# A change to a kernel

A Trainium2 kernel in Tile. Each change is traced through the code before it is run; then its result is given, and at the end why.

## The reference

~~~python
import numpy as np
import jax
import jax.numpy as jnp
def _softmax(x, axis=-1):
    return jax.nn.softmax(x, axis=axis)
def _gelu(x):
    return jax.nn.gelu(x, approximate=True)
def _silu(x):
    return jax.nn.silu(x)
def _sigmoid(x):
    return jax.nn.sigmoid(x)
def _layernorm(x, axis=-1, eps=1e-05):
    m = jnp.mean(x, axis=axis, keepdims=True)
    v = jnp.var(x, axis=axis, keepdims=True)
    return (x - m) / jnp.sqrt(v + eps)
def _scatter_add(tgt, idx, src, axis=0):
    return tgt.at[idx].add(src)
def _segment_sum(src, seg, n):
    return jax.ops.segment_sum(src, seg, n)
kernel_name = 'mk_cond_resid_d1_seqx_r4_d7d879'
def setup_inputs(seed: int=0):
    np.random.seed(seed)
    _w = jnp.asarray
    def _rec_inputs():
        import jax
        import jax.numpy as jnp
        _rk = jax.random.key(seed)
        x = -0.0005207 + 1.001 * jax.random.normal(jax.random.fold_in(_rk, 1), (16, 256, 256), jnp.float32)
        _lenS = 256 - jax.random.randint(jax.random.fold_in(_rk, 7), (16,), 0, max(1, 256 // 4) + 1, jnp.int32)
        _lenS2 = 256 - jax.random.randint(jax.random.fold_in(_rk, 8), (16,), 0, max(1, 256 // 4) + 1, jnp.int32)
        fside_Bx8_0 = jax.random.uniform(jax.random.fold_in(_rk, 11), (16, 8), jnp.float32, 0.0, 0.556406)
        condB_sharedgateprob = jax.random.uniform(jax.random.fold_in(_rk, 12), (16,), jnp.float32, 0.0, 0.794948)
        return (x, fside_Bx8_0, condB_sharedgateprob)
    x, fside_Bx8_0, condB_sharedgateprob = _rec_inputs()
    def _L0_cond_setup():
        import jax, jax.numpy as jnp
        import numpy as np
        E, B, S, D, F = (8, 2, 256, 256, 1024)
        key = jax.random.key(seed)
        ks = jax.random.split(key, 9)
        sc_d = 1.0 / np.sqrt(D)
        sc_f = 1.0 / np.sqrt(F)
        hidden_states = jax.random.normal(ks[0], (B, S, D), dtype=jnp.float32)
        gating_probs = jax.nn.softmax(jax.random.normal(ks[1], (B, E), dtype=jnp.float32), axis=-1)
        shared_gate_prob = jax.nn.sigmoid(jax.random.normal(ks[2], (B, 1), dtype=jnp.float32))
        Wg = jax.random.normal(ks[3], (E, D, F), dtype=jnp.float32) * sc_d
        Wu = jax.random.normal(ks[4], (E, D, F), dtype=jnp.float32) * sc_d
        Wd = jax.random.normal(ks[5], (E, F, D), dtype=jnp.float32) * sc_f
        Sg = jax.random.normal(ks[6], (D, F), dtype=jnp.float32) * sc_d
        Su = jax.random.normal(ks[7], (D, F), dtype=jnp.float32) * sc_d
        Sd = jax.random.normal(ks[8], (F, D), dtype=jnp.float32) * sc_f
        return {'hidden_states': hidden_states, 'gating_probs': gating_probs, 'shared_gate_prob': shared_gate_prob, 'Wg': Wg, 'Wu': Wu, 'Wd': Wd, 'Sg': Sg, 'Su': Su, 'Sd': Sd}
    _L0_cond_all = _L0_cond_setup()
    _L0_cond_in = {k: v for k, v in _L0_cond_all.items() if k in ('Wg', 'Wu', 'Wd', 'Sg', 'Su', 'Sd')}
    del _L0_cond_all
    return {'x': x, 'fside_Bx8_0': fside_Bx8_0, 'condB_sharedgateprob': condB_sharedgateprob, 'L0_cond_Wg': _L0_cond_in['Wg'], 'L0_cond_Wu': _L0_cond_in['Wu'], 'L0_cond_Wd': _L0_cond_in['Wd'], 'L0_cond_Sg': _L0_cond_in['Sg'], 'L0_cond_Su': _L0_cond_in['Su'], 'L0_cond_Sd': _L0_cond_in['Sd']}
def reference(x, fside_Bx8_0, condB_sharedgateprob, L0_cond_Wg, L0_cond_Wu, L0_cond_Wd, L0_cond_Sg, L0_cond_Su, L0_cond_Sd):
    import jax
    import jax.numpy as jnp
    def _L0_cond_ref(hidden_states, gating_probs, shared_gate_prob, Wg, Wu, Wd, Sg, Su, Sd):
        import jax, jax.numpy as jnp
        import numpy as np
        E, B, S, D, F = (8, 2, 256, 256, 1024)
        h = hidden_states
        g = jnp.einsum('bsd,edf->ebsf', h, Wg)
        u = jnp.einsum('bsd,edf->ebsf', h, Wu)
        expert_outs = jnp.einsum('ebsf,efd->ebsd', jax.nn.silu(g) * u, Wd)
        expert_output = jnp.einsum('be,ebsd->bsd', gating_probs, expert_outs)
        shared = jnp.einsum('bsf,fd->bsd', jax.nn.silu(h @ Sg) * (h @ Su), Sd)
        sg = shared_gate_prob[:, :, None]
        return (1.0 - sg) * expert_output + sg * shared
    x = x + _L0_cond_ref(x, fside_Bx8_0, condB_sharedgateprob[:, None], L0_cond_Wg, L0_cond_Wu, L0_cond_Wd, L0_cond_Sg, L0_cond_Su, L0_cond_Sd)
    return x
_drawn_inputs = setup_inputs
def setup_inputs(seed=0):
    import zlib
    import numpy as np
    out = dict(_drawn_inputs(seed))
    spreads = {}
    factors = {}
    for name, (base, spread) in spreads.items():
        noise = np.random.default_rng([zlib.crc32(name.encode()), seed]).standard_normal(out[name].shape)
        drawn = base * np.exp(spread * noise) if base else spread * noise
        out[name] = jnp.asarray(drawn.astype(out[name].dtype))
    for name, factor in factors.items():
        out[name] = (out[name] * factor).astype(out[name].dtype)
    return out
~~~

## The kernel

This version passes the check below. Parts that the changes do not touch are left out, as marked.

~~~python
import heapq
from collections import deque
from contextlib import ExitStack
import concourse.bass as bass
import concourse.tile as tile
from concourse import mybir
from concourse.bass import ts
from concourse.masks import make_identity
from concourse._compat import with_exitstack
F32 = mybir.dt.float32
BF16 = mybir.dt.bfloat16
AF = mybir.ActivationFunctionType
ALU = mybir.AluOpType
P = 128
TB = 256
POINTS = (-1, 0, 1, 2)
PAIRS = ((0, 1), (0, 2), (1, 2), (0, 3), (1, 3), (2, 3))
RANK = {
    "first": 4, "q": 2.6, "dc": 2.45, "acc": 0.3, "g": -5.1, "cp": 1.6, "seed": -0.05, "s": -2.0,
    "lagx": 1.5, "sc": 6.1, "bank": (6.6, 7.1, 8.6, 15.9, 16.4, 16.9, 17.3), "ev": 0.55, "p": 1.8, "xc":
    0.7, "st": -3.8, "qa": -2.25, "da": 0.25, "ga": -3.25, "pace": 3, "m0": -0.6, "m1": 3.25, "xm": 0,
    "w": 16, "mp": 8, "m2": 1.5, "ml": 1.75, "lagw": 1.25, "wp": 0.05, "wq": 0.6, "wqa": 0, "wdc": 1.45,
    "ws": 1.0, "wseed": 0.2, "wxc": 1.7, "to": (-12, 6, -6, -19, -34), "back": (0, 72, -6, -33, 4, 80,
    20),
}
class Buf:
    def __init__(self, tag, name):
        self.tag, self.name = tag, name
        self.goes_to = tag
        self.users = 0
        self.tile = None
    def __getitem__(self, key):
        return self.tile[key]
class Op:
    def __init__(self, engine, length, lag, rank, emit, deps, new, uses):
        self.engine, self.length, self.lag, self.rank, self.emit = engine, length, lag, rank, emit
        self.new, self.uses = new, uses
        self.after = []
        self.kb = None
        self.port = False
        self.ahead = 0
        self.stream = 0 if engine == "PE" else None
        self.missing = 0
        for d in deps:
            if d is not None:
                d.after.append(self)
                self.missing += 1
class Plan:
    HOP = 0.25
    KB = 0.0035
    def __init__(self):
        self.ops = []
        self.slots = {}
        self.shifts = []
    def tag(self, tag, tiles):
        self.slots[tag] = deque(tiles)
    def shift(self, takes, gives):
        pile = [sum(len(tiles) for _, _, tiles in takes), gives]
        self.shifts += [(rank, tag, tiles, pile) for rank, tag, tiles in takes]
    def add(self, engine, length, rank, emit, deps=(), new=(), uses=(), lag=None, kb=None, port=False):
        lag = self.HOP if lag is None else lag
        op = Op(engine, length, lag, rank, emit, deps, list(new), list(uses))
        for b in [*op.new, *op.uses]:
            b.users += 1
        op.kb = kb
        op.port = port
        if engine == "PE" and op.new and op.new[0].tag == "dn" or "dn" in [b.tag for b in op.uses]:
            op.stream = 1 if engine == "PE" else None
        self.ops.append(op)
        return op
    def run(self):
# ... lines 72 to 76 left out
        at = {id(op): 0.0 for op in self.ops}
# ... lines 78 to 92 left out
        def leave(t):
            pile = leaving[id(t)]
            pile[0] -= 1
            del leaving[id(t)]
            if not pile[0]:
                for tag, tiles in pile[1]:
                    free[tag].extend(tiles)
        while left:
            while events and events[0][0] <= now + 1e-9:
                _, _, kind, op = heapq.heappop(events)
                if kind == 0:
                    heapq.heappush(ready[op.engine], (op.rank + op.ahead, serial[id(op)], op))
                elif kind == 1:
                    for b in [*op.new, *op.uses]:
                        b.users -= 1
# ... lines 108 to 112 left out
            for e in ready:
# ... lines 114 to 116 left out
                while ready[e]:
                    item = heapq.heappop(ready[e])
                    if e == "PE" and item[:2] != lines[item[2].stream][0]:
                        held.append(item)
                        continue
                    if all(free[b.tag] and turn[b.tag][0] is b for b in item[2].new) and all(
                        b.tile is not None for b in item[2].uses
                    ):
# ... lines 125 to 134 left out
                if e == "PE":
                    lines[took.stream].popleft()
                    while shifts and shifts[0][0] <= took.rank:
                        _, tag, tiles, pile = shifts.popleft()
                        for t in tiles:
# ... lines 140 to 160 left out
            if left:
                if not events:
                    raise RuntimeError("the plan has come to a stop")
                now = max(now, events[0][0])
        return order
# ... lines 166 to 179 left out
):
    nc = tc.nc
    B, S, D = x.shape
    E, _, F = Wg.shape
    NE = E + 1
    NG = B // 4
    NHALF = F // (4 * P)
    W = 12
    assert D == 2 * P and S == TB
    const = ctx.enter_context(tc.tile_pool(name="const", bufs=1))
    psum = ctx.enter_context(tc.tile_pool(name="psum", bufs=1, space=bass.MemoryType.PSUM))
    dram = ctx.enter_context(tc.tile_pool(name="dram", bufs=1, space=bass.MemoryType.DRAM))
    same_queue = mybir.DependencyInfo(mybir.DependencyClass.NoSync, mybir.DependencyReason.DATA)
    plan = Plan()
    add = plan.add
    def tags(tag, shape, n, pool=const):
        tiles = [pool.tile(shape, F32, tag=f"{tag}{i}", name=f"{tag}{i}") for i in range(n)]
        plan.tag(tag, tiles)
        return tiles
# ... lines 199 to 202 left out
    tags("T", [P, 2, TB], 0, psum)
    tags("xd", [P, 4, TB], 4)
    tags("xp", [P, 3, TB], 6)
    tags("wb", [P, 4, 2, P], 4)
    tags("wp", [P, 3, P], 16)
    tags("pq", [P, 4, TB], 8)
    tags("s", [P, 2, TB], 3)
    tags("sg", [P, 2, TB], 5)
    tags("h", [P, 2, TB], 10)
    tags("ev", [P, 4, 2 * TB], 2)
    tags("g", [P, TB], 0)
    tags("acc", [P, 8, TB], 0)
    tags("wd", [P, 2, 7, P], 0)
    tags("xio", [P, 2, D], 0)
    def parts(t, n, size):
        return [t[:, k * size : (k + 1) * size] for k in range(n)]
    def arena(name, n):
        return const.tile([P, n], F32, tag=name, name=name)
    def blocks(flat):
        return [v.rearrange("p (a t) -> p a t", t=TB) for v in flat]
    big = [arena(f"big{k}", 8 * TB) for k in range(3)]
    big_h = [blocks(parts(t, 4, 2 * TB)) for t in big]
    big_acc = [t.rearrange("p (a t) -> p a t", t=TB) for t in big]
    big_ev = [t.rearrange("p (a t) -> p a t", t=2 * TB) for t in big]
    low = [arena(f"low{k}", 14 * P) for k in range(2)]
    low_wd = [t.rearrange("p (f n q) -> p f n q", f=2, n=7) for t in low]
    low_wp = [[v.rearrange("p (n q) -> p n q", q=P) for v in parts(t, n, 3 * P)] for t, n in zip(low, (4, 2))]
    low_g = [parts(low[0], 7, TB)[6:], parts(low[1], 7, TB)[4:]]
    side = arena("side", 8 * TB)
    side_xio = blocks(parts(side, 4, 2 * TB))
    side_wb = [v.rearrange("p (c n q) -> p c n q", c=4, n=2) for v in parts(side, 2, 8 * P)]
    plan.slots["h"].extend([*big_h[0], *big_h[1], *big_h[2]])
    plan.slots["wd"].append(low_wd[0])
    plan.slots["wp"].extend(low_wp[1])
    plan.slots["g"].extend(low_g[1])
    plan.slots["xio"].extend(side_xio)
    MM = 0.433
    TR = 0.16
    def dve(n, stt=False):
        return (0.2 if stt else 0.12) + n * 0.00112
    def act(n):
        return 0.13 + n * 0.0009
    def pool(n):
        return 0.17 + n * 0.00215
    ident = const.tile([P, P], F32, tag="ident", name="ident")
    make_identity(nc, ident)
    zero = const.tile([P, 2 * TB], BF16, tag="zero", name="zero")
    nc.vector.memset(zero, 0.0)
    none = const.tile([P, 1], F32, tag="none", name="none")
    nc.scalar.activation(none, zero[:, 0:1], AF.Silu)
    p_bc = const.tile([P, B, E], F32, tag="p_bc", name="p_bc")
    coef = const.tile([P, NE, B], F32, tag="coef", name="coef")
    oms = const.tile([P, B], F32, tag="oms", name="oms")
    nc.gpsimd.dma_start(
        p_bc.rearrange("p b e -> p (b e)"),
        probs.rearrange("b e -> (b e)")[None, :].broadcast_to([P, B * E]),
    )
    nc.gpsimd.dma_start(coef[:, E, :], shared_prob[None, :].broadcast_to([P, B]))
    def make_coef():
        nc.vector.tensor_scalar(oms, coef[:, E, :], -1.0, 1.0, ALU.mult, ALU.add)
        nc.vector.tensor_tensor(
            coef[:, 0:E, :],
            p_bc.rearrange("p b e -> p e b"),
            oms.rearrange("p (o b) -> p o b", o=1).broadcast_to([P, E, B]),
            ALU.mult,
        )
    coef_op = add("DVE", 0.8, -2, make_coef)
    for n in range(9):
        nc.tensor.matmul(
            banks[n % 3].rearrange("p a t -> p (a t)"), zero[:, 0:P], zero, start=True, stop=True
        )
    def load(rank, dst, src, kb, deps=(), new=(), uses=(), late=0, engine="SP"):
        queue = {"SP": nc.sync, "ACT": nc.scalar}[engine]
        return add(
            engine, 0.5, rank, lambda: queue.dma_start(dst(), src), deps, new, uses, lag=2.2 + late, kb=kb
        )
    def tt(engine, rank, o, a, b, op, n, deps, new=(), uses=(), port=True):
        eng, length = (nc.vector, dve(n)) if engine == "DVE" else (nc.gpsimd, pool(n))
        return add(engine, length, rank, lambda: eng.tensor_tensor(o(), a(), b(), op), deps, new, uses, port=port)
    def stt(rank, o, a, c, b, op, n, deps, new=(), uses=(), port=True):
        return add(
            "DVE", dve(n, port is False), rank,
            lambda: nc.vector.scalar_tensor_tensor(o(), a(), c() if callable(c) else c, b(), ALU.mult, op),
            deps, new, uses, port=port,
        )
    def sources(e):
        return (Wg[e], Wu[e], Wd[e]) if e < E else (Sg, Su, Sd)
    down_w, down_wop = {}, {}
    base, baseop = {}, {}
    pair, pairop = {}, {}
    def load_base(m, e, half, rank, ranks=None):
        b = Buf("wb", f"wb_{m}_{e}_{half}")
        src = [
            sources(e)[m][ts(part, P), ts(half, 4 * P)].rearrange("p (c q) -> p c q", q=P)
            for part in range(2)
        ] if m < 2 else None
        late = 0 if rank < 0 else 8
        ru, rv = ranks or (rank, rank)
        if m == 2:
            rows = sources(e)[2][ts(half, 4 * P), :].rearrange("(c p) (k q) -> p c k q", p=P, q=P)
        engine = "ACT" if ranks and m == 0 else "SP"
        if m == 2:
            u = v = load(ru, lambda: b.tile, rows, 512, [], [b], late=late)
        else:
            u = load(ru, lambda: b[:, :, 0, :], src[0], 256, [], [b], late=late, engine=engine)
            v = load(rv, lambda: b[:, :, 1, :], src[1], 256, [], [], [b], late=late)
        ops = []
        for i, t in enumerate(POINTS):
            r, x_ = (lambda i=i: b[:, i, 1, :]), (lambda i=i: b[:, i, 0, :])
            if t == 0:
                op = v
            elif abs(t) == 1:
                op = tt("POOL", rank + 1, r, r, x_, ALU.add if t > 0 else ALU.subtract, P, [u, v], uses=[b])
            else:
                op = stt(rank + 1, r, x_, float(t), r, ALU.add, P, [u, v], uses=[b])
            ops.append(op)
        base[m, e, half], baseop[m, e, half] = b, (u, ops)
    def make_pair(m, e, half, k, rank):
        i, j = PAIRS[k]
        d = POINTS[j] - POINTS[i]
        w, (u, rops) = base[m, e, half], baseop[m, e, half]
        b = Buf("wp", f"wp_{m}_{e}_{half}_{k}")
        r = tt(
            "POOL", rank, lambda: b[:, 0, :], lambda: w[:, j, 1, :], lambda: w[:, i, 1, :], ALU.subtract, P,
            [rops[i], rops[j]], [b], [w],
        )
        def rr():
            return b[:, 0:1, :].broadcast_to([P, 2, P])
        def uu():
            return w[:, i : j + 1 : j - i, 0, :]
        if d == 1:
            o = tt("POOL", rank, lambda: b[:, 1:3, :], rr, uu, ALU.subtract, 2 * P, [r, u], [], [b, w])
        elif e == half == 0:
            o = add(
                "ACT", act(2 * P), rank, lambda: nc.scalar.mul(b[:, 1:3, :], uu(), float(d)), [r, u], uses=[b, w]
            )
            o = tt("POOL", rank, lambda: b[:, 1:3, :], rr, lambda: b[:, 1:3, :], ALU.subtract, 2 * P, [o], [], [b])
        else:
            o = stt(rank, lambda: b[:, 1:3, :], uu, -float(d), rr, ALU.add, 2 * P, [r, u], [], [b, w])
        pair[m, e, half, k], pairop[m, e, half, k] = b, o
    def load_raw(ranks):
        b = Buf("wb", "wb_raw")
        ops = [
            load(
                ranks[m], lambda m=m: b[:, :, m, :],
                sources(0)[m][ts(1, P), 0 : 4 * P].rearrange("p (c q) -> p c q", q=P), 256,
                [], [b] if m == 0 else [], [b] if m else [], engine=("SP", "ACT")[m],
            )
            for m in range(2)
        ]
        return b, ops
    def load_down(e, half, rank):
        b = Buf("wd", f"wd_{e}_{half}")
        s = sources(e)[2][ts(half, 4 * P), :].rearrange("(f c p) (k q) -> p f c k q", c=2, p=P, k=2)
        ops = {
            n: load(rank, lambda n=n: b[:, :, n, :], s[:, :, c, k, :], 128, [], [b] if n == 0 else [], [] if n == 0 else [b], late=8)
            for n, (c, k) in enumerate(((0, 0), (1, 0), (1, 1), (0, 1)))
        }
        def sub(o, a, c, deps):
            return tt(
                "POOL", rank + 1, lambda: b[:, :, o, :], lambda: b[:, :, a, :], lambda: b[:, :, c, :],
                ALU.subtract, 2 * P, deps, uses=[b],
            )
        t1 = sub(4, 3, 0, [ops[3], ops[0]])
        t2 = sub(5, 2, 4, [t1, ops[2]])
        t3 = sub(3, 2, 3, [t1, ops[2]])
        t4 = sub(6, 5, 1, [t2, ops[1]])
        place = {1: (0, ops[0]), 2: (1, ops[1]), 3: (2, ops[2]), 4: (6, t4), 5: (4, t1), 6: (5, t2), 7: (3, t3)}
        down_w[e, half], down_wop[e, half] = b, place
    def load_rows(e, half, rank):
        b = Buf("xd", f"wr_{e}_{half}")
        s = sources(e)[2][ts(half, 4 * P), :].rearrange("(c p) d -> p c d", p=P)
        def rows():
            return b.tile
        return rows, b, load(rank, rows, s, 512, [], [b])
    xd, xdop, xp, xpop = {}, {}, {}, {}
    kept, keptop = {}, {}
    def keep(key, shape, b, buf, deps, rank, kb):
        d = dram.tile(shape, F32, tag=f"keep_{key}", name=f"keep_{key}")
        kept[key] = d
        keptop[key] = add(
            "SP", 0.5, rank, lambda: nc.sync.dma_start(d, b[:, :, :]), deps, uses=[buf], lag=2.2, kb=kb
        )
    class Slice:
        def __init__(self, buf, n):
            self.buf, self.n = buf, n
        def __getitem__(self, key):
            flat = self.buf.tile.rearrange("p a t -> p (a t)")[:, ts(self.n, 3 * TB)]
            return flat.rearrange("p (a t) -> p a t", a=3)[key]
    def make_xd(g, a, rank, load_rank, sum_rank):
        b = Buf("xd", f"xd_{g}_{a}")
        done = {}
        for n in range(2):
# ... lines 396 to 401 left out
            def transposes(pt=pt, xin=xin):
                for k in range(2):
                    for h in range(2):
                        nc.tensor.transpose(pt[:, k, ts(h, P)], xin[:, h, ts(k, P)], ident)
            rank_n = rank + n / 2
            tr = add("PE", 4 * TR, rank_n, transposes, [ld], [pt], [xin])
            y = add(
                "ACT", act(TB), rank_n, lambda n=n, pt=pt: nc.scalar.copy(b[:, 2 + n, :], pt[:, 1, :]), [tr],
                [b] if n == 0 else [], [pt] if n == 0 else [pt, b],
            )
            if t == 0:
                o = add(
                    "ACT", act(TB), rank_n, lambda n=n, pt=pt: nc.scalar.copy(b[:, n, :], pt[:, 0, :]), [tr, y],
                    [], [pt, b],
                )
            else:
                o = stt(
                    sum_rank, lambda n=n: b[:, n, :], lambda n=n: b[:, 2 + n, :], -float(t),
                    lambda pt=pt: pt[:, 0, :], ALU.add, TB, [tr, y], [], [pt, b], False,
                )
# ... lines 422 to 425 left out
    def make_raw(a, rank, load_rank):
        b = Buf("pq", f"raw_{a}")
        done = []
        for n in range(2):
# ... lines 430 to 434 left out
            def transposes(pt=pt, xin=xin):
                for k in range(2):
                    for h in range(2):
                        nc.tensor.transpose(pt[:, k, ts(h, P)], xin[:, h, ts(k, P)], ident)
            tr = add("PE", 4 * TR, rank, transposes, [ld], [pt], [xin])
            def copy(n=n, pt=pt):
                nc.scalar.copy(b[:, n : n + 3 : 2, :], pt[:, :, :])
            done.append(
                add(
                    "ACT", act(2 * TB), rank, copy, [tr],
                    [b] if n == 0 else [], [pt] if n == 0 else [pt, b],
                )
            )
        raw[a] = (b, done)
    def sum_raw(a, rank, after):
        b, copies = raw[a]
        done = {}
        for n in range(2):
# ... lines 453 to 455 left out
            if t:
                o = stt(
                    rank, lambda n=n: b[:, n, :], lambda n=n: b[:, 2 + n, :], -float(t),
                    lambda n=n: b[:, n, :], ALU.add, TB, [*copies, *after], [], [b],
                )
# ... lines 461 to 463 left out
    aside = {}
    def make_xp(g, k, rank, put_aside=False):
        i, j = PAIRS[k]
        d = POINTS[j] - POINTS[i]
        (bi, yi), (bj, yj) = xdop[g, i // 2][i], xdop[g, j // 2][j]
        ti, tj = xd[g, i // 2], xd[g, j // 2]
        if put_aside:
            new = k % 2 == 0
            buf = aside[g, k // 2] = Buf("ev", f"aside_{g}_{k}") if new else aside[g, k // 2]
            b = Slice(buf, k % 2)
        else:
            new = True
            buf = b = Buf("xp", f"xp_{g}_{k}")
        src = [ti] if ti is tj else [ti, tj]
        s = tt(
            "DVE", rank, lambda: b[:, 0, :], lambda: ti[:, i % 2, :], lambda: tj[:, j % 2, :], ALU.add, TB,
            [bi, bj], [buf] if new else [], src if new else [buf, *src],
        )
        if d != 1:
            s = add("ACT", act(TB), rank, lambda: nc.scalar.mul(b[:, 0, :], b[:, 0, :], 1.0 / d), [s], uses=[buf])
        n7 = stt(
            rank, lambda: b[:, 1, :], lambda: tj[:, 2 + j % 2, :], -1.0, lambda: b[:, 0, :], ALU.subtract, TB,
            [s, yj], uses=[buf, tj],
        )
        n6 = tt(
            "POOL", rank, lambda: b[:, 2, :], lambda: ti[:, 2 + i % 2, :], lambda: b[:, 0, :], ALU.subtract, TB,
            [s, yi], uses=[buf, ti],
        )
        if not put_aside:
            xp[g, k], xpop[g, k] = b, (s, n7, n6)
        keep(f"p_{g}_{k}", [P, 3, TB], b, buf, [s, n7, n6], rank + 2, 384)
    def load_xd(g, a, rank):
        b = Buf("xd", f"xd_{g}_{a}_{rank}")
        op = load(rank, lambda: b.tile, kept[f"d_{g}_{a}"], 512, [keptop[f"d_{g}_{a}"]], [b])
        xd[g, a] = b
        xdop[g, a] = {2 * a: (op, op), 2 * a + 1: (op, op)}
    def load_xp(g, k, rank):
        b = Buf("xp", f"xp_{g}_{k}_{rank}")
        op = load(rank, lambda: b.tile, kept[f"p_{g}_{k}"], 384, [keptop[f"p_{g}_{k}"]], [b])
        xp[g, k], xpop[g, k] = b, (op, op, op)
    FIRST, LAST = RANK["first"], NE * NHALF * NG - RANK["w"]
    def star(n):
        return FIRST <= n < LAST
    def mm(length, rank, o, w, mv, start, stop, onto, deps, new=(), uses=()):
        return add(
            "PE", length, rank,
            lambda: nc.tensor.matmul(o(), w(), mv(), start=start, stop=stop, skip_group_check=onto),
            deps, new, uses,
        )
    hidden = {}
    def diagonal(n, m, unit, a, rank, pq, consume):
        e, half, g = unit
# ... lines 516 to 518 left out
        bank = Buf("D", f"D_{name}")
# ... lines 520 to 522 left out
        for h, i in enumerate((2 * a + 1, 2 * a)):
            ps.append(
                mm(
                    MM, rank + 1 / 8 + h / 100, lambda h=h: bank[:, h, :], lambda i=i: w[:, i, 0, :],
                    lambda i=i: xb[:, i % 2, :], h == 0, True, h == 1, [u, xo[i][0], *ps],
                    [bank] if h == 0 else [], [w, xb] if h == 0 else [w, xb, bank],
                )
            )
        sp = add(
            "ACT", act(2 * TB), rank + (RANK["p"] if star(n) else RANK["wp"] if n >= LAST else 0.3),
            lambda: nc.scalar.copy(p_[:, 2 - 2 * a : 4 - 2 * a, :], bank[:, :, :]), ps,
            [p_] if new else [], [bank] if new else [bank, p_],
        )
        for h, i in enumerate((2 * a + 1, 2 * a)):
            qs.append(
                mm(
                    MM, rank + 9 / 8 + h / 100, lambda h=h: bank[:, h, :], lambda i=i: w[:, i, 1, :],
                    lambda i=i: xb[:, 2 + i % 2, :], False, True, True, [rops[i], xo[i][1], sp],
                    [], [w, xb, bank],
# ... lines 542 to 544 left out
        for h, i in enumerate((2 * a + 1, 2 * a)):
            first = new and h == 0
            ops[i] = tt(
                "DVE", rank + (RANK["q"] if star(n) else RANK["wq"] if n >= LAST else 0.6), lambda i=i: q_[:, i, :], lambda h=h: bank[:, h, :],
                lambda i=i: p_[:, 3 - i, :], ALU.subtract, TB, [*qs, *ops.values()],
                [q_] if first else [], [bank, p_] if first else [bank, p_, q_], False,
            )
            ops[i].ahead = RANK["qa"] if star(n) else RANK["wqa"] if n >= LAST else 0
        consume(bank, [*ops.values()], rank + (RANK["dc"] if star(n) else RANK["wdc"] if n >= LAST else 0.7), [(2 * a + 1, 2 * a + 1), (2 * a, 2 * a)])
        return ops
    def offdiagonal(n, unit, k, rank, pqs, pqops, consume):
        e, half, g = unit
        i, j = PAIRS[k]
        xb, xo = xp[g, k], xpop[g, k]
        mb = Buf("M", f"M_{n}_{k}")
        m1 = []
        for m in range(2):
            w, wo = pair[m, e, half, k], pairop[m, e, half, k]
            m1.append(
                mm(
                    MM, rank + m / 100, lambda m=m: mb[:, m, :], lambda w=w: w[:, 0, :], lambda: xb[:, 0, :],
                    m == 0, True, m == 1, [wo, xo[0], *m1], [mb] if m == 0 else [], [w, xb] if m == 0 else [w, xb, mb],
                )
            )
        for m in range(2):
            w, wo = pair[m, e, half, k], pairop[m, e, half, k]
            p_, q_ = pqs[m]
            s, xbank = Buf("s", f"s_{m}_{n}_{k}"), Buf("X", f"X_{m}_{n}_{k}")
            so = tt(
                "POOL", rank + m - (RANK["s"] if star(n) else RANK["ws"]), lambda s=s: s[:, :, :], lambda q_=q_: q_[:, i : j + 1 : j - i, :],
                lambda p_=p_: p_[:, 3 - j : 4 - i : j - i, :], ALU.subtract, 2 * TB, [pqops[m][i], pqops[m][j]],
# ... lines 576 to 591 left out
    LAGX = RANK["lagx"]
    def offdiagonal_w(n, m, unit, k, rank, pq, pqops, consume):
        e, half, g = unit
# ... lines 595 to 605 left out
        m1 = mm(
            MM, rank, lambda: mb[:, 0, :], lambda: w[:, 0, :], lambda: xb[:, 0, :], True, True, False,
            [wo, xo[0]], [mb], [w, xb],
        )
        seed = tt(
            "DVE", rank + 0.2, lambda: xbank[:, :, :],
            lambda: mb[:, 0:1, :].broadcast_to([P, 2, TB]), lambda: s[:, :, :], ALU.add, 2 * TB,
            [so, m1], [xbank], [mb, s], False,
        )
# ... lines 615 to 624 left out
        e, half, g = unit
        r0 = W * n
# ... lines 627 to 634 left out
        def gate(key):
            def consume(bank, deps, rank, _):
                b = Buf("sg", f"sg_{n}_{key}")
                op = add(
                    "ACT", act(2 * TB), rank,
                    lambda: nc.scalar.activation(b[:, :, :], bank[:, :, :], AF.Silu), deps, [b], [bank],
                )
                sgs[key] = (b, op)
            return consume
# ... lines 644 to 669 left out
                    def view(k, xb=xb):
                        return xb.tile[:, 2 * k : 2 * k + 2, :]
# ... lines 672 to 698 left out
    def unit_up(n, unit):
        e, half, g = unit
        r0 = W * n
        sgs, hb = {}, {}
        acc = Buf("acc", f"acc_{n}")
        state = {"acc": [], "new": True}
        pairs = {}
        def scale(b, h, block, rank, deps):
            return add(
                "ACT", act(TB), rank,
                lambda: nc.scalar.mul(b[:, h, :], b[:, h, :], coef[:, e, 4 * g + block : 4 * g + block + 1]),
                [*deps, coef_op], uses=[b],
            )
# ... lines 712 to 728 left out
        def acc_pair(k, rank, x, deps, uses, port):
            i, j = PAIRS[k]
            def view():
                a = acc[:, 3 - j, :]
                return bass.AP(a.tensor, a.offset, [*a.ap[:1], [(1 + i + j) * TB, 2], [(j - i) * TB, 2], [1, TB]])
            def twice():
                a = x()
                return bass.AP(a.tensor, a.offset, [*a.ap[:1], [0, 2], [TB, 2], [1, TB]])
# ... lines 737 to 757 left out
        def sum_pair(k, rank, b, x, deps, uses, port):
            gb = Buf("g", f"g_{n}_{k}")
            op = tt("DVE", rank, lambda: gb[:, :], x, lambda: b[:, 1, :], ALU.add, TB, deps, [gb], [b, *uses], port)
            pairs[k] = (gb, op)
# ... lines 762 to 798 left out
    total = {g: [dram.tile([P, k, 2 * TB], F32, tag=f"total_{g}_{k}", name=f"total_{g}_{k}") for k in (4, 3)] for g in range(NG)}
    totalop = {}
    ORDER = (1, 4, 2, 5, 7, 6, 3)
    DN = [1 + 5 / 8, 2 + 1 / 8, 2 + 5 / 8, 3 + 5 / 8, 4 + 5 / 8, 5 + 1 / 8, 5 + 5 / 8, 6 + 5 / 8, 7 + 5 / 8, 8 + 1 / 8, 8 + 5 / 8, 9 + 5 / 8, 10 + 5 / 8, 11 + 1 / 8]
    def unit_down_w(n, unit, hb, hops, pieces=None):
        e, half, g = unit
        r0 = W * (n + 1)
        ops_, bufs = {}, {}
        for f in range(2):
            a = {(row, c): hb[f, row, c] for row in range(2) for c in range(2)}
            o = {key: list(hops[f, key[0], key[1]].values()) for key in a}
            def sum_(engine, r, out_, x_, y_, op, deps, new):
                return tt(
                    engine, r0 + r, lambda: out_[:, :, :], lambda: x_[:, :, :], lambda: y_[:, :, :], op, 2 * TB,
                    deps, [out_] if new else [], [x_, y_] if new else [x_, y_] if out_ in (x_, y_) else [x_, y_, out_],
                )
# ... lines 815 to 822 left out
        ev, evops = None, []
        for i, k in enumerate(ORDER):
# ... lines 825 to 857 left out
            if i in (3, 6):
                first = e == 0 and half == 0
                k = (4, 3)[part]
                def store(ev=ev, part=part, first=first, k=k):
                    if first:
                        nc.gpsimd.dma_start(total[g][part], ev[:, 0:k, :])
                    else:
                        nc.gpsimd.dma_start(total[g][part], ev[:, 0:k, :], accum_op=ALU.add)
# ... lines 866 to 869 left out
        def __init__(self, buf, n):
            self.buf, self.n = buf, n
        def __getitem__(self, key):
            return self.buf.tile[:, 2 * self.n : 2 * self.n + 2, :][key]
    SIZES = (3, 3, 3, 4)
    star_total = {
        g: [dram.tile([P, k, 2 * TB], F32, tag=f"star_{g}_{a}", name=f"star_{g}_{a}") for a, k in enumerate(SIZES)]
        for g in range(NG)
    }
    starop = {}
    def unit_down(n, unit, hb, pairs, acc, state):
        e, half, g = unit
        r0 = W * n
        work = []
        for k, (i, j) in enumerate(PAIRS):
            w, wo = pair[2, e, half, k], pairop[2, e, half, k]
            gb, go = pairs[k]
            hbuf, h, ho = hb[i, j]
            lo = [ho, hb[j, i][2]]
            work.append((lambda w=w: w[:, 0, :], wo, lambda gb=gb: gb[:, :], [go], [w, gb]))
            work.append((lambda w=w: w[:, 1, :], wo, lambda hbuf=hbuf: hbuf[:, 1, :], lo, [w, hbuf]))
            work.append((lambda w=w: w[:, 2, :], wo, lambda hbuf=hbuf: hbuf[:, 0, :], lo, [w, hbuf]))
        w, (u, rops) = base[2, e, half], baseop[2, e, half]
        for at in range(8):
            i, part = (3 - at, 0) if at < 4 else (at - 4, 1)
            work.append(
                (lambda i=i, part=part: w[:, i, part, :], rops[i] if part else u, lambda at=at: acc[:, at, :],
                 state["acc"], [w, acc])
            )
        ev, evops = None, []
        for b in range(13):
            part, at = (b // 3, b % 3) if b < 9 else (3, b - 9)
            rank = r0 + (BANK[b % 3] + 4 * (b // 3) if b < 9 else BANK[b - 6])
            bank = Buf("dn", f"dn_{n}_{b}")
            ops = []
            for h in range(2):
                wv, wo, mv, mo, bufs = work[2 * b + h]
                ops.append(
                    mm(
                        MM, rank + h / 100, lambda bank=bank, h=h: bank[:, h, :], wv, mv, h == 0, True, h == 1,
                        [wo, *mo, *ops], [bank] if h == 0 else [], bufs if h == 0 else [*bufs, bank],
                    )
                )
            if at == 0:
                ev, evops = Buf("ev", f"ev_{n}_{part}"), []
            evops.append(
                add(
                    "ACT", act(2 * TB), rank + RANK["ev"],
                    lambda ev=ev, at=at, bank=bank: nc.scalar.copy(
                        ev[:, at, :], bank.tile.rearrange("p a t -> p (a t)")
                    ),
                    ops, [ev] if at == 0 else [], [bank] if at == 0 else [bank, ev],
                )
            )
            k = SIZES[part]
            if at == k - 1:
                first = n < NG + FIRST
                def store(ev=ev, part=part, first=first, k=k):
                    if first:
                        nc.gpsimd.dma_start(star_total[g][part], ev[:, 0:k, :])
                    else:
                        nc.gpsimd.dma_start(star_total[g][part], ev[:, 0:k, :], accum_op=ALU.add)
                starop[g, part] = add(
                    "POOL", 0.9, rank + 0.4, store, [*evops, starop.get((g, part))], uses=[ev],
                    lag=3.0, kb=256 * k * (1 if first else 1.8),
                )
    BANK = RANK["bank"]
    def load_sums(g, rank):
        b = Buf("acc", f"by_{g}")
        def view(at, n=1):
            flat = b.tile
            return flat[:, at : at + n, :] if n > 1 else flat[:, at, :]
        op = load(rank, lambda: b.tile.rearrange("p (a c) t -> p a (c t)", c=2), star_total[g][3], 1024, [starop[g, 3]], [b], late=2)
        return view, b, [op]
    def merge(g, rank):
        start = len(plan.ops)
        view, by, ops = load_sums(g, rank - 2.5)
        for k, (i, j) in enumerate(PAIRS):
# ... lines 948 to 950 left out
            def tv(at, n=1, t=t):
                return t.tile.rearrange("p a b c -> p (a b c)")[:, at * TB : (at + n) * TB]
            part, at = k // 2, k % 2
            src = star_total[g][part].rearrange("p a t -> p (a t)")[:, ts(at, 3 * TB)]
            ld = load(
                r - RANK["ml"], lambda tv=tv: tv(0, 3), src, 384, [starop[g, part]], [t], late=2,
            )
            cp = add(
                "ACT", act(2 * TB), r, lambda bank=bank, tv=tv: nc.scalar.copy(bank.tile.rearrange("p a t -> p (a t)"), tv(1, 2)),
                [ld], [bank], [t],
            )
            y = [
                tt(
                    "DVE", r, lambda at=at: view(4 + at), lambda at=at: view(4 + at), lambda h=h, bank=bank: bank[:, h, :], op, TB,
                    [cp, *ops], [], [by, bank], False,
                )
                for at, h, op in ((i, 1, ALU.add), (j, 0, ALU.subtract))
            ]
            c = tt(
                "DVE", r, lambda tv=tv: tv(0), lambda tv=tv: tv(0), lambda bank=bank: bank[:, 0, :], ALU.subtract, TB,
                [cp], [], [t, bank], False,
            )
            c = tt(
                "DVE", r, lambda bank=bank: bank[:, 0, :], lambda tv=tv: tv(0), lambda bank=bank: bank[:, 1, :],
                ALU.subtract, TB, [c, *y], [], [t, bank], False,
            )
            z = stt(
                r, lambda i=i, j=j: by.tile[:, 3 - j : 4 - i : j - i, :], lambda bank=bank: bank[:, 0:1, :].broadcast_to([P, 2, TB]),
                -1.0 / d, lambda i=i, j=j: by.tile[:, 3 - j : 4 - i : j - i, :], ALU.add, 2 * TB, [c, *ops], [], [by, bank], False,
            )
            ops = [*y, z]
        for i, t in enumerate(POINTS):
            if t:
                ops = [
                    stt(r, lambda i=i: view(4 + i), lambda i=i: view(3 - i), float(t), lambda i=i: view(4 + i), ALU.add, TB, ops, [], [by]),
                    *ops,
                ]
        for o in plan.ops[start:]:
            if o.engine in ("DVE", "POOL", "ACT"):
                o.ahead = RANK["mp"]
        neg = add(
            "ACT", act(2 * TB), r, lambda: nc.scalar.mul(view(1, 3)[:, 0:3:2, :], view(1, 3)[:, 0:3:2, :], -1.0), ops, [], [by]
        )
        dif = tt(
            "DVE", r, lambda: view(4, 3)[:, 0:3:2, :], lambda: view(4, 3)[:, 0:3:2, :], lambda: view(5, 3)[:, 0:3:2, :],
            ALU.subtract, 2 * TB, ops, [], [by],
# ... lines 997 to 999 left out
        ):
            def store(part=part, slot=slot, src=src):
                o = total[g][part][:, slot, :].rearrange("p (a t) -> p a t", a=2)
                nc.gpsimd.dma_start(o, view(src[0], 3)[:, 2::-2, :] if src[1] else view(src[0], 3)[:, 0:3:2, :], accum_op=ALU.add)
            totalop[g, part] = add(
                "POOL", 0.9, r, store, [*deps, totalop[g, part]], uses=[by], lag=3.0, kb=256 * 1.8
            )
    PACE = RANK["pace"]
    class Part:
        def __init__(self, buf, n):
            self.buf, self.n = buf, n
        def __getitem__(self, key):
            return self.buf.tile[:, 2 * self.n : 2 * self.n + 2, :][key]
# ... lines 1013 to 1019 left out
            def view(b=b, at=at, n=n):
                flat = b.tile
                if n == 2:
                    flat = flat.rearrange("p a b c -> p (a b c)")
                else:
                    flat = flat.rearrange("p a b -> p (a b)")
                return flat[:, ts(at, 2 * TB)]
# ... lines 1027 to 1032 left out
    IN_W = [("wb", 0, 2), ("wb", 1, 2), ("wb", 0, 2), ("wb", 1, 2), ("wd", 0, 2), ("wd", 1, 2), ("wd", 2, 2)]
    IN_EV = [("ev", i % 4, 1) for i in range(7)]
    def finish(g, pieces, rank, out_rank, store_it=True):
# ... lines 1036 to 1038 left out
        def comb(o, a, c, op):
            r = tt(
                "POOL" if o in (2, 3, 4) else "DVE", rank, m[o][0], m[a][0], m[c][0], op, 2 * TB,
                [*seen[o], seen[a][0], seen[c][0]],
                uses=list({id(m[q][1]): m[q][1] for q in (o, a, c)}.values()),
            )
            for k in (a, c):
                seen[k].append(r)
            seen[o] = [r]
            return r
# ... lines 1049 to 1058 left out
        for row in range(2):
            for bp in range(2):
# ... lines 1061 to 1063 left out
                xin = Part(spare[bp], row) if store_it else Part(Buf("xio", f"xr_{g}_{blk}"), 0)
                second = store_it and row
                ld = load(
                    rank - 1, lambda xin=xin: xin[:, :, :], view, 256, [],
# ... lines 1068 to 1070 left out
                def transposes(pt=pt, row=row, bp=bp):
                    for h in range(2):
                        for k in range(2):
                            v = m[res[row, k][0]][0]()
                            nc.tensor.transpose(
                                pt[:, h, ts(k, P)], v[:, bp * TB + h * P : bp * TB + (h + 1) * P], ident
                            )
# ... lines 1078 to 1081 left out
                )
                o = tt(
                    "DVE", r + 0.2, lambda xin=xin: xin[:, :, :], lambda pt=pt: pt[:, :, :],
                    lambda xin=xin: xin[:, :, :], ALU.add, 2 * TB, [tr, ld], [], [pt, xin.buf], False,
# ... lines 1086 to 1093 left out
    def last_down(n, unit, hb, hops, rows, basis):
        e, half, g = unit
        r0 = W * (n + 1) + 1
        view, w, wo = rows
        for step, (blk, h) in enumerate((blk, h) for blk in (0, 3, 1, 2) for h in range(2)):
            bp, row = divmod(blk, 2)
            xin, ready = basis[blk]
            bank = Buf("X", f"ld_{blk}_{h}")
            last = None
            for c in range(4):
                t = hb[c // 2, row, c % 2]
                last = mm(
                    MM, r0 + step + c / 5, lambda bank=bank: bank[:, 0, :],
                    lambda t=t, bp=bp, h=h: t[:, bp, ts(h, P)], lambda c=c: view()[:, c, :],
                    c == 0, c == 3, False, [wo, hops[c // 2, row, c % 2][bp], last],
                    [bank] if c == 0 else [], [w, t] if c == 0 else [w, t, bank],
                )
            o = tt(
                "DVE", r0 + step, lambda xin=xin, h=h: xin[:, h, :], lambda bank=bank: bank[:, 0, :],
                lambda xin=xin, h=h: xin[:, h, :], ALU.add, TB, [last, ready], [], [bank, xin.buf], False,
            )
            add(
                "SP", 0.6, r0 + step,
                lambda xin=xin, h=h, blk=blk: nc.sync.dma_start(out[4 * g + blk, ts(h, P), :], xin[:, h, :]),
                [o], uses=[xin.buf], lag=2.2, kb=128,
            )
    units = [(e, half, g) for e in range(NE) for half in range(NHALF) for g in range(NG)]
    end = len(units) - 1
    for n, unit in enumerate(units):
        e, half, g = unit
        r0 = W * n
        if n == 0:
            make_raw(0, -14, -20)
            load_base(0, e, half, -16, (-20, -16))
            first_raw = load_raw((-19, -17.5))
            load_base(1, e, half, -15, (-18, -15))
            make_raw(1, -5.5, -17)
        elif g == 0:
            for m in range(2):
                load_base(m, e, half, r0 - W + 3 * m - 8)
        if g == 0:
            for k in range(len(PAIRS)):
                for m in range(2):
                    make_pair(m, e, half, k, r0 + 2 * k + m - (8 if n else -4))
            if not star(n):
                load_down(e, half, r0 + W - 8)
            else:
                load_base(2, e, half, r0 - 3)
                for k in range(len(PAIRS)):
                    make_pair(2, e, half, k, r0 + 2 * k + 1)
        if n == end:
            rows = load_rows(e, half, r0 - 2)
        if n == 1:
            for a in range(2):
                make_xd(g, a, -3.4 + 2 * a, -14, -3 + 2 * a)
            for k in range(len(PAIRS)):
                make_xp(g, k, 5 + k)
            for a in range(2):
                make_xd(2, a, 3.2 + 2 * a, -13, 5 + 2 * a)
            for k in range(len(PAIRS)):
                make_xp(2, k, 11 + k / 2, True)
        elif n == 3:
            for a in range(2):
                make_xd(g, a, r0 - W + 6 * a - 4, r0 - W + 6 * a - 6, r0 - W + 6 * a - 7)
            for k in range(len(PAIRS)):
                make_xp(g, k, r0 + 2 * k - 5)
        elif n == 4:
            for a in range(2):
                load_xd(g, a, r0 - W + 6 * a - 4)
            for k in range(len(PAIRS)):
                make_xp(g, k, r0 + 2 * k - 5)
        elif n:
            if n > 2:
                for a in range(2):
                    load_xd(g, a, r0 - W + 6 * a - 4)
            for k in range(len(PAIRS)):
                load_xp(g, k, r0 + 2 * k - 5)
        if n == end:
            basis = finish(g, load_pieces(g, IN_W, r0 - 2 * W + 1), r0 - 2 * W + 4, r0 - 2 * W + 10.3, False)
        if star(n):
            unit_down(n, unit, *unit_up(n, unit))
            continue
        for k in range(NG):
            if n == LAST + int(RANK["m0"] + RANK["m1"] * k + RANK["m2"]):
                merge(k, W * (LAST + RANK["m0"] + RANK["m1"] * k))
        hb, hops = unit_up_w(n, unit)
        if n == end:
            last_down(n, unit, hb, hops, rows, basis)
        elif n == end - 1:
            pieces = load_pieces(g, IN_EV, r0 + W - 1)
            unit_down_w(n, unit, hb, hops, pieces)
            finish(g, pieces, r0 + 2 * W + 1, r0 + 2 * W + 4.2)
        elif n > end - NG:
            unit_down_w(n, unit, hb, hops)
            finish(g, load_pieces(g, IN_W, r0 + 2 * W + 2), r0 + 2 * W + (4, 11)[g], r0 + 2 * W + (11, 13.5)[g])
        else:
            unit_down_w(n, unit, hb, hops)
    def bank(tag, to, rank, n):
        b = Buf(tag, f"bank_{tag}")
        b.goes_to = to
        add(
            "PE", 0.25 * n, rank,
            lambda: [
                nc.tensor.matmul(b.tile.rearrange("p a t -> p (a t)"), zero[:, 0:P], zero, start=True, stop=True)
                for _ in range(n)
            ],
            new=[b],
        )
    r0, r1 = W * FIRST, W * LAST
    bank("M", "X", r0 - 0.01, 1)
    bank("X", "T", r1 + RANK["xm"], 0)
    for k, (tag, view) in enumerate((("acc", big_acc[0]), ("acc", big_acc[1]), ("ev", big_ev[2]))):
        plan.shift([(r0 + RANK["to"][k], "h", big_h[k])], [(tag, [view])])
        plan.shift([(r1 + (RANK["back"][k] if k != 1 else W * (RANK["m0"] + 3 * RANK["m1"]) + 14), tag, [view])], [("h", big_h[k])])
    plan.shift([(r0 + RANK["to"][3], "wd", low_wd[:1])], [("wp", low_wp[0]), ("g", low_g[0])])
    for k in range(2):
        plan.shift(
            [(r1 + RANK["back"][3], "wp", low_wp[k]), (r1 + RANK["back"][4 + 2 * k], "g", low_g[k])], [("wd", [low_wd[k]])]
        )
    plan.shift([(r0 + RANK["to"][4], "xio", side_xio)], [("wb", side_wb)])
    plan.shift([(r1 + RANK["back"][5], "wb", side_wb)], [("xio", side_xio)])
    last = {}
    for op in plan.run():
        at = len(nc.cur_bb.bb.instructions)
        op.emit()
        for ins in nc.cur_bb.bb.instructions[at:]:
            if ins.engine in last:
                tc.add_manual_dep(ins, last[ins.engine], same_queue, reason="plan")
            last[ins.engine] = ins.name
_INS = [
# ... lines 1224 to 1233 left out
_OUTS = [((16, 256, 256), "float32")]
def kernel(**inputs):
# ... lines 1236 to 1242 left out
    for name in _INS:
        a = _np.ascontiguousarray(inputs[name])
        arrays[f"in_{name}_dram"] = a
        args.append(nc.dram_tensor(f"in_{name}_dram", a.shape, _mybir.dt.from_np(a.dtype), kind="ExternalInput").ap())
    for i, (shape, dtype) in enumerate(_OUTS):
        dt = _mybir.dt.from_np(_np.dtype(dtype))
        args.append(nc.dram_tensor(f"out_{i}_dram", shape, dt, kind="ExternalOutput").ap())
# ... lines 1250 to 1255 left out
~~~

## The check

Each version is built for the chip and then run in the instruction-level simulator with its race detector on. The run must end, and the outputs must be finite and agree with the reference within bounds. A version can fail by a data race, a semaphore race, a deadlock, NaN or inf, wrong values, a read of memory that it has not written, or a refusal by the build. The simulator fills memory that was never written with NaN and refuses most reads of bytes that still belong to an earlier tile. Tile gives a tile its slot at its first write; tiles of one tag take their slots in the order in which the code first writes them, while other ready work may be reordered; a deadlock over slots is found when the kernel is built.

## Change 1, to the kernel above

~~~diff
--- before.py
+++ after.py
@@ -16,12 +16,12 @@
 POINTS = (-1, 0, 1, 2)
 PAIRS = ((0, 1), (0, 2), (1, 2), (0, 3), (1, 3), (2, 3))
 RANK = {
-    "first": 4, "q": 2.6, "dc": 2.45, "acc": 0.3, "g": -5.1, "cp": 1.6, "seed": -0.05, "s": -2.0,
-    "lagx": 1.5, "sc": 6.1, "bank": (6.6, 7.1, 8.6, 15.9, 16.4, 16.9, 17.3), "ev": 0.55, "p": 1.8, "xc":
-    0.7, "st": -3.8, "qa": -2.25, "da": 0.25, "ga": -3.25, "pace": 3, "m0": -0.6, "m1": 3.25, "xm": 0,
-    "w": 16, "mp": 8, "m2": 1.5, "ml": 1.75, "lagw": 1.25, "wp": 0.05, "wq": 0.6, "wqa": 0, "wdc": 1.45,
-    "ws": 1.0, "wseed": 0.2, "wxc": 1.7, "to": (-12, 6, -6, -19, -34), "back": (0, 72, -6, -33, 4, 80,
-    20),
+    "first": 4, "q": 2.85, "dc": 2.95, "acc": 3.05, "g": -5.35, "cp": 1.1, "seed": -0.8, "s": 0.75,
+    "lagx": 1.0, "sc": 16.6, "bank": (6.6, 7.1, 8.6, 15.9, 16.4, 16.9, 17.3), "ev": 0.3, "p": 0.3, "xc":
+    0.2, "st": 1.7, "qa": -2.0, "da": -1.5, "ga": -4.75, "pace": 4, "m0": 0.4, "m1": 3.25, "xm": 0, "w":
+    16, "mp": 4, "m2": 1.5, "ml": 2.75, "lagw": 1.25, "wp": -0.2, "wq": 0.35, "wqa": -2.5, "wdc": 0.7,
+    "ws": 1.5, "wseed": 0.2, "wxc": 1.2, "pa": -3.5, "hd": (), "ph": 7.0, "pd": 0.75, "xh": 5.25, "to":
+    (-15, -6, -33, -13, -49), "back": (36, 81, -9, -33, -38, 74, 23),
 }
 class Buf:
     def __init__(self, tag, name):
@@ -236,14 +236,14 @@
     plan.slots["wp"].extend(low_wp[1])
     plan.slots["g"].extend(low_g[1])
     plan.slots["xio"].extend(side_xio)
-    MM = 0.433
+    MM = 0.431
     TR = 0.16
     def dve(n, stt=False):
         return (0.2 if stt else 0.12) + n * 0.00112
     def act(n):
-        return 0.13 + n * 0.0009
+        return 0.24 + n * 0.0007
     def pool(n):
-        return 0.17 + n * 0.00215
+        return 0.43 + n * 0.00183 if n < 4 * P else 1.365
     ident = const.tile([P, P], F32, tag="ident", name="ident")
     make_identity(nc, ident)
     zero = const.tile([P, 2 * TB], BF16, tag="zero", name="zero")
@@ -313,8 +313,14 @@
                 op = v
             elif abs(t) == 1:
                 op = tt("POOL", rank + 1, r, r, x_, ALU.add if t > 0 else ALU.subtract, P, [u, v], uses=[b])
+            elif e == half == 0:
+                op = stt(rank + 1, r, x_, float(t), r, ALU.add, P, [u, v], uses=[b])
             else:
-                op = stt(rank + 1, r, x_, float(t), r, ALU.add, P, [u, v], uses=[b])
+                twice = Buf("wp", f"twice_{m}_{e}_{half}")
+                op = add(
+                    "ACT", act(P), rank + 1, lambda: nc.scalar.mul(twice[:, 0, :], x_(), float(t)), [u, v], [twice], [b]
+                )
+                op = tt("POOL", rank + 1, r, r, lambda: twice[:, 0, :], ALU.add, P, [op], [], [b, twice])
             ops.append(op)
         base[m, e, half], baseop[m, e, half] = b, (u, ops)
     def make_pair(m, e, half, k, rank):
@@ -332,13 +338,13 @@
             return w[:, i : j + 1 : j - i, 0, :]
         if d == 1:
             o = tt("POOL", rank, lambda: b[:, 1:3, :], rr, uu, ALU.subtract, 2 * P, [r, u], [], [b, w])
-        elif e == half == 0:
+        elif e == 0 and half == 1 and m in RANK["hd"]:
+            o = stt(rank, lambda: b[:, 1:3, :], uu, -float(d), rr, ALU.add, 2 * P, [r, u], [], [b, w])
+        else:
             o = add(
-                "ACT", act(2 * P), rank, lambda: nc.scalar.mul(b[:, 1:3, :], uu(), float(d)), [r, u], uses=[b, w]
+                "ACT", act(2 * P), rank - RANK["pa"], lambda: nc.scalar.mul(b[:, 1:3, :], uu(), float(d)), [r, u], uses=[b, w]
             )
             o = tt("POOL", rank, lambda: b[:, 1:3, :], rr, lambda: b[:, 1:3, :], ALU.subtract, 2 * P, [o], [], [b])
-        else:
-            o = stt(rank, lambda: b[:, 1:3, :], uu, -float(d), rr, ALU.add, 2 * P, [r, u], [], [b, w])
         pair[m, e, half, k], pairop[m, e, half, k] = b, o
     def load_raw(ranks):
         b = Buf("wb", "wb_raw")
@@ -1134,13 +1140,13 @@
         if g == 0:
             for k in range(len(PAIRS)):
                 for m in range(2):
-                    make_pair(m, e, half, k, r0 + 2 * k + m - (8 if n else -4))
+                    make_pair(m, e, half, k, r0 + 2 * k + m - (RANK["ph"] if n == 4 else 8 if n else -4))
             if not star(n):
                 load_down(e, half, r0 + W - 8)
             else:
                 load_base(2, e, half, r0 - 3)
                 for k in range(len(PAIRS)):
-                    make_pair(2, e, half, k, r0 + 2 * k + 1)
+                    make_pair(2, e, half, k, r0 + 2 * k + (RANK["pd"] if n == 4 else 1))
         if n == end:
             rows = load_rows(e, half, r0 - 2)
         if n == 1:
@@ -1161,7 +1167,7 @@
             for a in range(2):
                 load_xd(g, a, r0 - W + 6 * a - 4)
             for k in range(len(PAIRS)):
-                make_xp(g, k, r0 + 2 * k - 5)
+                make_xp(g, k, r0 + 2 * k - RANK["xh"])
         elif n:
             if n > 2:
                 for a in range(2):
@@ -1174,7 +1180,7 @@
             unit_down(n, unit, *unit_up(n, unit))
             continue
         for k in range(NG):
-            if n == LAST + int(RANK["m0"] + RANK["m1"] * k + RANK["m2"]):
+            if n == LAST + min(11 + k, int(RANK["m0"] + RANK["m1"] * k + RANK["m2"])):
                 merge(k, W * (LAST + RANK["m0"] + RANK["m1"] * k))
         hb, hops = unit_up_w(n, unit)
         if n == end:
~~~

### Trace

1. The hunks, in order.
   - `RANK` gets new numbers, plus the keys `pa`, `hd`, `ph`, `pd` and `xh`. These touch plan priorities and the ranks at which arenas move between the tags `h`, `acc`, `ev`, `wd`, `wp`, `g`, `xio` and `wb`.
   - `MM`, `act` and `pool` change modelled lengths only.
   - `load_base`: for t=2, outside e=half=0, the DVE instruction becomes an ACT multiply into a new `wp` buffer `twice`, then a Pool add.
   - `make_pair`: for d != 1, all pairs now use ACT then Pool, written into `b[:, 1:3, :]`.
   - The unit loop: `ph` and `pd` apply at n=4.
   - `make_xp` at n=4 uses `xh`.
   - The merge condition gains `min(11 + k, ...)`.

2. Names. The new reads are `RANK["pa"]`, `["hd"]`, `["ph"]`, `["pd"]` and `["xh"]`, and all five are in the new dictionary. `m in RANK["hd"]` tests the empty tuple and is always false, so that arm is dead. `to` still has five entries and `back` seven, matching indices 0..4 and 0..6.

3. Does the new lambda in `load_base` bind late to the wrong slice? `lambda: nc.scalar.mul(twice[:, 0, :], x_(), float(t))` reads `twice`, `x_` and `t` when it is emitted. The loop is over `POINTS = (-1, 0, 1, 2)`. The trips i=0 and i=2 take the `abs(t) == 1` arm and i=1 takes `op = v`. Only i=3 reaches the new arm, and it is the last trip. At emission t is 2, `x_` is bound with i=3 by its default, and `twice` was assigned once. The call makes its own scope, so m=0, 1 and 2 do not share it. `r` goes by value into `tt`.

4. Value of the t=2 combination. Before: r = x*2 + r. Now `twice = 2*x`, then `tt("POOL", ..., r, r, twice, ALU.add, P, [op], ...)` gives r + 2x. Doubling is exact in fp32, so the result is the same. `x_` is `b[:, 3, 0, :]`, written by load u; `r` is `b[:, 3, 1, :]`, written by load v. Both loads are deps of the ACT op, and the Pool op follows it. For m=2 one load fills both. Shapes are [128,128] on each side; `twice[:, 0, :]` of a [P,3,P] tile is also [128,128]. All operands are SBUF, so Pool can reach them.

5. Lifetime of `twice`. It is `new` on the ACT op and in `uses` of the Pool op, giving two users, so the plan does not recycle the tile between them. Its only read is of slice 0, written just before. A `wp` slot may be a view of `low0` or `low1`; the accesses are ordinary engine instructions and are tracked like the existing pair tiles.

6. `make_pair`, d=2 or 3. ACT writes d*u into `b[:, 1:3, :]`; Pool computes rr minus that in place. Before: u*(-d) + rr. The value is the same apart from rounding. `rr` reads `b[:, 0:1, :]`, written by `r`, which is in the ACT op's deps; the Pool op depends on ACT. Both ops list `b`, allocated by `r`. For m=2 the base source `w[:, i : j + 1 : j - i, 0, :]` has two entries: i=0, j=2 gives 0,2; i=0, j=3 gives 0,3; i=1, j=3 gives 1,3. The ACT rank is later than the Pool rank by 3.5, but the dependency holds Pool until ACT is done. The count in `missing` decides readiness.

7. Can `twice` starve the `wp` tag? Before the star phase there are 16 + 2 = 18 slots and 12 live pairs for m=0 and 1. For n=4, `load_base` has rank 48-12-8+3m, so `twice` has rank 29 or 32, ahead of its pairs at 41 and later. Six slots are free then unless pairs take them. In the star phase 18 + 4 = 22 slots face 18 live pairs. `twice` needs one slot briefly, and the deps of its ACT op are only DMA loads. Near LAST, `back[3]` = -33 removes six `wp` tiles; if none is spare at r1-19, `twice` waits for unit 55 to free one, and no op of unit 55 has it among its deps. No cycle appears in the deps.

8. Earlier arena departures. `to` now takes `big_h[2]` at 15, `big_h[0]` at 33 and `big_h[1]` at 42 (before: 42, 36, 54). `h` then falls to its ten own tiles while units 2 and 3 still run. Does something stop? A `leaving` tile goes only when free. Unit 3 needs eight `h` tiles for `hb[f, row, c]` plus sums, some in place (`out_ in (x_, y_)`); the count of new sum buffers is in left-out lines of `unit_down_w`. Down matmuls are their own PE stream (`op.stream = 1`), so unit 2 can drain while unit 3 waits. This is not closed by printed lines, nor shown to fail.

9. `wd` at 48-13 = 35: `low_wd[0]` is still held by units 0..3, whose down matmuls are users, so it leaves only after unit 3. `xio` to `wb` at -1 also waits for free tiles. `g` at `back[4]` = -38 loses one of four tiles; three remain. A `g` tile is released by its own `dn` matmul, consumed in pair order.

10. Merge. LAST = 72 - 16 = 56. With m0=0.4 and m2=1.5, `int` gives 1, 5, 8 and 11 for k=0..3; `min(11 + k, ...)` leaves them. So merge runs at n = 57, 61, 64 and 67, each once, all at or below end = 71. `totalop[g, part]` exists from units 0..3. Merge(3) precedes the finish of group 3 (called at n=71) and `unit_down_w` of n=67. Its accumulating store lists the previous `totalop` as a dep. Only the summation order moves.

11. `acc` after the star phase. `big_acc[0]` leaves at r1+36; merges 1..3 share `big_acc[1]`, which leaves at r1+12*10.15+14 = r1+135.8. Merge(3) loads near r1+119. Merge(2) releases `acc` after its stores, about r1+103, which need unit 62's total. The margin exists in rank, though the outcome depends on the left-out body of `run`. Could PE reach 135.8 first? Unit 67's diagonal matmuls start at r1+120 and its off-diagonal ones at r1+132, and the formula moves with m0 as the merge does.

12. Lag changes. `lagx` falls from 1.5 to 1.0; if X matmuls follow M by that lag, as the name suggests, fewer banks are held together. The bodies are partly left out. The other rank numbers move plan priority; edges among ops come from `deps`, and memory ordering comes from the automatic tracking, with manual deps following the same plan order. Changed lengths move the simulated plan only.

13. Weighing. Values and operands close in steps 3 to 6. The riskiest new access is Pool's in-place read of `twice`, closed by `[op], [], [b, twice]`. The remaining risk is a stop of the plan over `h`, `acc` or `wp` slots (steps 7, 8 and 11), which would show at build as `RuntimeError("the plan has come to a stop")`; no printed line produces one. The forecast is a pass.

Verdict before the run: it passes the check (chance of passing: 83 in 100).

### Result

The version passed the check. It also gave the right result on a Trainium2 chip.

## Why change 1 passed

A near version gave wrong values:

~~~text
output 0 (16, 256, 256): relative error 1.715e-01 (under 2e-2 is asked for); farthest at (12, 54, 158): 0.7868511080741882 for 3.1855995655059814
~~~

From that version to this one:

~~~diff
--- before.py
+++ after.py
@@ -19,8 +19,8 @@
     "first": 4, "q": 2.85, "dc": 2.95, "acc": 3.05, "g": -5.35, "cp": 1.1, "seed": -0.8, "s": 0.75,
     "lagx": 1.0, "sc": 16.6, "bank": (6.6, 7.1, 8.6, 15.9, 16.4, 16.9, 17.3), "ev": 0.3, "p": 0.3, "xc":
-    0.2, "st": 1.7, "qa": -2.0, "da": -1.5, "ga": -4.75, "pace": 3, "m0": 0.4, "m1": 4.75, "xm": 0, "w":
-    16, "mp": 8, "m2": 1.5, "ml": 1.75, "lagw": 1.25, "wp": 0.8, "wq": 1.35, "wqa": -0.75, "wdc": 1.2,
-    "ws": 1.0, "wseed": 0.2, "wxc": 1.2, "pa": -3.5, "hd": (), "ph": 7.0, "pd": 0.5, "xh": 5, "to":
-    (-15, -12, -9, 11, -46), "back": (27, 69, -6, -27, -20, 71, 20),
+    0.2, "st": 1.7, "qa": -2.0, "da": -1.5, "ga": -4.75, "pace": 4, "m0": 0.4, "m1": 3.25, "xm": 0, "w":
+    16, "mp": 4, "m2": 1.5, "ml": 2.75, "lagw": 1.25, "wp": -0.2, "wq": 0.35, "wqa": -2.5, "wdc": 0.7,
+    "ws": 1.5, "wseed": 0.2, "wxc": 1.2, "pa": -3.5, "hd": (), "ph": 7.0, "pd": 0.75, "xh": 5.25, "to":
+    (-15, -6, -33, -13, -49), "back": (36, 81, -9, -33, -38, 74, 23),
 }
 class Buf:
@@ -237,5 +237,5 @@
     plan.slots["g"].extend(low_g[1])
     plan.slots["xio"].extend(side_xio)
-    MM = 0.433
+    MM = 0.431
     TR = 0.16
     def dve(n, stt=False):
@@ -1181,5 +1181,5 @@
             continue
         for k in range(NG):
-            if n == LAST + int(RANK["m0"] + RANK["m1"] * k + RANK["m2"]):
+            if n == LAST + min(11 + k, int(RANK["m0"] + RANK["m1"] * k + RANK["m2"])):
                 merge(k, W * (LAST + RANK["m0"] + RANK["m1"] * k))
         hb, hops = unit_up_w(n, unit)
~~~

The easiest break is that `merge(k, ...)` is called only when `n` equals one exact number, and nothing reports a merge that never comes. `units` has 9 × 2 × 4 = 72 entries, so `end` is 71, and `LAST` is 72 − 16 = 56. With `"m0": 0.4, "m1": 3.25, "m2": 1.5` the offsets are 1, 5, 8 and 11, so the merges are planned at n = 57, 61, 64 and 67. Group k is finished at n = 68 + k, so each merge comes first.

The near version has `"m1": 4.75` and no `min`. Its offsets are 1, 6, 11 and int(16.15) = 16, and n = 72 does not exist. `merge(3, ...)` is never planned, so group 3's `star_total` never reaches `total`. Group 3 is batches 12 to 15. The message puts the farthest error at batch 12, with finite values and relative error 0.1715, which fits a lost part of the sum.

In this version `"m1": 3.25` already keeps the trip in range, and `min(11 + k, ...)` changes nothing. At 4.75 the `min` would give 14, so n = 70, before group 3's finish at 71; that combination was not run. The deciding rule comes from the code. The new `twice` path is in both versions and is ordered by `[op], [], [b, twice]`.

The trace in hindsight. The forecast was right. Step 10 decided it: it computed the offsets 1, 5, 8 and 11, placed the merges at n = 57, 61, 64 and 67 against `end` = 71, and put merge 3 before the finish of group 3. That is the condition the near version breaks. Steps 3 to 6 soundly close the new operands and values. Steps 8, 11 and 12 rested on left-out lines of `unit_down_w`, `run` and the off-diagonal bodies. The pass settles their doubts about a stop over `h`, `wp` or `acc` slots for these ranks only. The last step named the `twice` read as riskiest, while the near failure lay at the merge trip.

To carry over. When a tuning constant feeds an equality test on a loop index, compute the trip for every k and check that it exists and comes before the code that consumes its result; a missed trip here drops one group's partial sum without any error.
